# A change to a kernel

A Trainium2 kernel in raw Bass for eight cores. Each change is traced through the code before it is run; then its result is given, and at the end why.

## The inputs

From the reference program:

~~~python
kernel_name = 'mk_seq_preln_d1_jaxref_r8_187753'
_drawn_inputs = setup_inputs
def setup_inputs(seed: int=0):
    np.random.seed(seed)
    _w = jnp.asarray
    def _L0_attn_setup():
        import jax, jax.numpy as jnp
        import numpy as np
        N, L, D_IN, H, HD, D_OUT = (4, 256, 128, 16, 64, 128)
        DIM = H * HD
        key = jax.random.key(seed)
        ks = jax.random.split(key, 5)
        s_in = 1.0 / np.sqrt(D_IN)
        s_d = 1.0 / np.sqrt(DIM)
        return {'data': jax.random.normal(ks[0], (N, L, D_IN), jnp.float32), 'W_qkv': jax.random.uniform(ks[1], (D_IN, 3 * DIM), jnp.float32, -s_in, s_in), 'b_qkv': jax.random.uniform(ks[2], (3 * DIM,), jnp.float32, -s_in, s_in), 'W_out': jax.random.uniform(ks[3], (DIM, D_OUT), jnp.float32, -s_d, s_d), 'b_out': jax.random.uniform(ks[4], (D_OUT,), jnp.float32, -s_d, s_d)}
    _L0_attn_in = _L0_attn_setup()
    def _L0_ffn_setup():
        import jax, jax.numpy as jnp
        import numpy as np
        E = 8
        H = 128
        M = 256
        K = 2
        SE = 1
        BSZ, SEQ = (2, 128)
        W_SCALE = 0.02
        key = jax.random.key(seed)
        ks = jax.random.split(key, 9)
        return {'x': jax.random.normal(ks[0], (BSZ, SEQ, H), jnp.float32), 'gate_w': jax.random.normal(ks[1], (E, H), jnp.float32) * W_SCALE, 'beta': jnp.zeros((E,), jnp.float32), 'gate_proj_w': jax.random.normal(ks[2], (E, H, M), jnp.float32) * W_SCALE, 'up_proj_w': jax.random.normal(ks[3], (E, H, M), jnp.float32) * W_SCALE, 'down_proj_w': jax.random.normal(ks[4], (E, M, H), jnp.float32) * W_SCALE, 'shared_gate_w': jax.random.normal(ks[5], (SE, H, M), jnp.float32) * W_SCALE, 'shared_up_w': jax.random.normal(ks[6], (SE, H, M), jnp.float32) * W_SCALE, 'shared_down_w': jax.random.normal(ks[7], (SE, M, H), jnp.float32) * W_SCALE}
    _L0_ffn_in = _L0_ffn_setup()
    _d = {'L0_attn_data': _L0_attn_in['data'], 'L0_attn_W_qkv': _L0_attn_in['W_qkv'], 'L0_attn_b_qkv': _L0_attn_in['b_qkv'], 'L0_attn_W_out': _L0_attn_in['W_out'], 'L0_attn_b_out': _L0_attn_in['b_out'], 'L0_ffn_gate_w': _L0_ffn_in['gate_w'], 'L0_ffn_beta': _L0_ffn_in['beta'], 'L0_ffn_gate_proj_w': _L0_ffn_in['gate_proj_w'], 'L0_ffn_up_proj_w': _L0_ffn_in['up_proj_w'], 'L0_ffn_down_proj_w': _L0_ffn_in['down_proj_w'], 'L0_ffn_shared_gate_w': _L0_ffn_in['shared_gate_w'], 'L0_ffn_shared_up_w': _L0_ffn_in['shared_up_w'], 'L0_ffn_shared_down_w': _L0_ffn_in['shared_down_w']}
    _x0 = _d['L0_attn_data']
    _d['L0_attn_data'] = jax.random.normal(jax.random.fold_in(jax.random.key(seed), 1), (8, 512, 128), dtype=_x0.dtype)
    del _x0
    return _d
def setup_inputs(seed=0):
    import zlib
    import numpy as np
    out = dict(_drawn_inputs(seed))
    spreads = {'L0_ffn_beta': (0.0, 0.8)}
    factors = {'L0_attn_W_qkv': 3.154,
     'L0_attn_b_out': 3.063,
     'L0_ffn_gate_w': 8.0,
     'L0_ffn_gate_proj_w': 8.0,
     'L0_ffn_up_proj_w': 8.0,
     'L0_ffn_down_proj_w': 8.0,
     'L0_ffn_shared_gate_w': 6.906,
     'L0_ffn_shared_up_w': 6.82,
     'L0_ffn_shared_down_w': 6.831}
    for name, (base, spread) in spreads.items():
        noise = np.random.default_rng([zlib.crc32(name.encode()), seed]).standard_normal(out[name].shape)
        drawn = base * np.exp(spread * noise) if base else spread * noise
        out[name] = jnp.asarray(drawn.astype(out[name].dtype))
    for name, factor in factors.items():
        out[name] = (out[name] * factor).astype(out[name].dtype)
    return out
~~~

## The kernel

This version passes the check below. Parts that the changes do not touch are left out, as marked.

~~~python
from contextlib import ExitStack
import numpy as np
import concourse.bacc as bacc
import concourse.mybir as mybir
from concourse.bass_utils import run_bass_kernel_spmd
F32, F32R, F16, U32 = mybir.dt.float32, mybir.dt.float32r, mybir.dt.float16, mybir.dt.uint32
ALU, ACT, AX = mybir.AluOpType, mybir.ActivationFunctionType, mybir.AxisListType
NCORES = 8
P = 128
L = 512
D = 128
HD = 64
NPAIR = 8
DIM = 2 * HD * NPAIR
KT = L // P
NE, M = 8, 256
MT = M // P
NEXP = NE + 1
WE = 2 * M + MT * D
EPS = 1e-5
SCALE = float(HD) ** -0.5
SHIFT = 32.0
VD = 2 * HD + 1
RAW_SLOTS = 5
BIAS_AT = 2 * P
GATE_AT = BIAS_AT + 3 * NPAIR + 1
FIRST_COLS = GATE_AT + 2 * NE
def build_program():
    nc = bacc.Bacc("TRN2", target_bir_lowering=False, num_devices=NCORES)
    def given(name, shape):
        return nc.dram_tensor(name, shape, F32, kind="ExternalInput").ap()
# ... lines 32 to 38 left out
    out_t = nc.dram_tensor("out_t", (D, L), F32, kind="ExternalOutput").ap()
    ctx = ExitStack()
    with ctx:
        def sb(name, shape, dt):
            return ctx.enter_context(nc.sbuf_tensor(name, shape, dt))
        def sem(name):
            return ctx.enter_context(nc.semaphore(name))
        def sems(names):
            return [sem(n) for n in names.split()]
        def bank(name, cols=512):
            return ctx.enter_context(nc.psum_tensor(name, [P, cols], F32))
        def wait(eng, s, n):
            if n > 0:
                eng.wait_ge(s, n)
# ... lines 53 to 66 left out
        q1, q2, k1, k2 = (qk[:, :, :, j] for j in range(4))
        nat = sb("nat", [P, 2, 4, L], F32R)
        oT = sb("oT", [P, 2, L], F32R)
        kept = w_exp[:, NEXP - 3:, :, :].rearrange("p n s w -> p (n s w)")
# ... lines 71 to 83 left out
        first = sb("first_s", [P, FIRST_COLS], F32)
        bias, gate = first[:, BIAS_AT:GATE_AT], first[:, GATE_AT:]
        eps = sb("eps", [P, 1], F32)
        stats = sb("stats", [P, KT, 6], F32)
# ... lines 88 to 95 left out
        both = sb("both", [P, KT, 2, NE], F32)
        c_pad = wv[:, 0, 0:KT * P].rearrange("p (t r) -> p t r", t=KT)
        c_hl = c_pad[:, :, 0:2 * NE].rearrange("p t (s e) -> p t s e", s=2)
        sel16 = sb("sel16", [P, NE], F32)
        h_sp = qk[:, 0].rearrange("p h s q -> p (h s q)").rearrange("p (b s m q) -> p b s m q", b=2, s=2, m=MT)
        sl = e32[:, 0].rearrange("p (m q) -> p m q", m=MT)
        sc = e32[:, 1].rearrange("p (m q) -> p m q", m=MT)
        prob32 = prob[:, :, :, :, :].rearrange("p a b c d -> p (a b c d)").bitcast(F32)
        hf = prob32[:, 0:4 * L].rearrange("p (b m q) -> p b m q", b=2, m=MT)
        o_out = prob32[:, 6 * L:7 * L]
        cT = nat[:, 0, 0]
        sel = nat[:, 0, 1:3].rearrange("r j (e m) -> r (j e) m", m=P)
        o_chan = raw[:, (RAW_SLOTS - 1) * WE:(RAW_SLOTS - 1) * WE + L]
        qk_pair, ox_pair = bank("qk_bank", 2 * L), bank("ox_bank", 2 * L)
        qv_bank, k_bank = qk_pair[:, 0:L], qk_pair[:, L:]
        o_bank, x_bank = ox_pair[:, 0:L], ox_pair[:, L:]
        s_bank = [bank(f"scores{i}", 2 * L) for i in range(2)]
        quarter = [b[:, s * L:(s + 1) * L] for b in s_bank for s in range(2)]
        H = L // 2
        HALF = [slice(j * H, (j + 1) * H) for j in range(2)]
        HT = KT // 2
        LAST = NPAIR - 1
        KEPT = 4
        def o_at(u):
            return xn if u % 2 else o_sb
        def oT_at(u):
            return kept[:, u * 2 * L:(u + 1) * 2 * L].rearrange("p (s q) -> p s q", s=2) if u < KEPT else oT
        s_x = sems("x_in0 x_in1")
        s_xt = sem("xt_in")
        s_wr = sems("raw_qk0_in raw_qk1_in raw_v_in raw_qk_second_in raw_qk_rest_in raw_wo_in")
        s_cst, s_oz, s_sel, s_eps, s_stat, s_mv, s_lv, s_rstd, s_xn = sems("identity o_zeros selectors eps stats mean_var log_var rstd normalised")
        s_tr, s_xh, s_xl, s_x2 = sems("x_transposed x_hi x_lo residual_by_tokens")
        s_whi, s_wsp = sems("w_hi w_split")
        s_v, s_vh, s_vl, s_ones, s_k2 = sems("v_done v_hi v_lo v_ones k2_ones")
        s_q, s_k, s_kf, s_ot, s_y, s_mt = sems("q_done k_done first_copies ot_done y_done mt_done")
        s_mm, s_sm, s_pv, s_exp = sems("max_mm scores_done pv_done exp_done")
        s_qh, s_kh, s_oh, s_mr = sems("q_hi k_hi o_hi mrow")
        s_ql, s_kl, s_ol, s_mx, s_on, s_rec, s_ya, s_pl, s_pd = sems("q_lo k_lo o_lo maxed o_norm o_rec y_acc p_lo p_lo_vector")
        s_put = [sems(f"put_even{h} put_odd{h}") for h in range(2)]
        s_of, s_wo, s_xv, s_ph = sems("ones_first wo_lo x_hi_vector last_p_hi")
        s_mp = sems("m_put0 m_put1")
        s_er = sems(" ".join(f"raw_expert{i}" for i in range(RAW_SLOTS)))
        s_eh, s_el, s_ev = sems("expert_hi expert_lo expert_lo_vector")
        s_gs, s_lg, s_rt, s_sg, s_cz = sems("gate_split logits route_step route_exp c_zeros")
        s_rw, s_ct, s_cx = sems("router_weights c_transposed c_by_expert")
        s_oc, s_osp = sems("o_by_channels o_split")
        m_cb = sem("c_bcast")
        m_g, m_u, m_silu, m_sc, m_h, m_hh, m_hl, m_hv, m_dn = sems("g_done u_done silu scaled h_done h_hi h_lo h_lo_vector down_done")
        m_end = sem("last_down_done")
        s_o, s_out = sems("out_done out_put")
        PUT = 4 * 16
        def put_count(u):
            return PUT * ((u + 1) // 2)
        def split3(pe, out_ap, sta_hi, sta_lo, mov_hi, mov_lo, start=True, stop=True):
            pe.matmul(out_ap, sta_hi, mov_hi, start=start, stop=False)
            pe.matmul(out_ap, sta_hi, mov_lo, start=False, stop=False)
            return pe.matmul(out_ap, sta_lo, mov_hi, start=False, stop=stop)
        x2_bank = (qv_bank, quarter[3])
        xT_bank = (o_bank, quarter[1], quarter[1], o_bank)
        def ln_tiles(g):
            for i in range(HT):
                t = (g % 2) * HT + i
                yield t, (xn[:, t, :] if g < 2 else x2_bank[g % 2][:, i * D:(i + 1) * D])
        def ln_stats(dve, g):
            for t, src in ln_tiles(g):
                dve.bn_stats(stats[:, t, :], src).then_inc(s_stat, 1)
        def ln_aggr(dve, g):
            dve.wait_ge(s_stat, HT * (g + 1))
            for t, _ in ln_tiles(g):
                dve.bn_aggr(mv[:, t, :], stats[:, t, :]).then_inc(s_mv, 1)
        def ln_rstd(act, g):
            ts = slice((g % 2) * HT, (g % 2 + 1) * HT)
            act.wait_ge(s_mv, HT * (g + 1))
            act.activation(logvar[:, ts], mv[:, ts, 1], ACT.Ln, bias=eps[:, 0:1]).then_inc(s_lv, 1)
            act.wait_ge(s_lv, g + 1)
            act.activation(rstd[:, ts], logvar[:, ts], ACT.Exp, scale=-0.5).then_inc(s_rstd, 1)
        def ln_norm(dve, g):
            dve.wait_ge(s_rstd, g + 1)
            for t, src in ln_tiles(g):
                dve.tensor_scalar(xn[:, t, :], src, mv[:, t, 0:1], rstd[:, t:t + 1],
                                  ALU.subtract, ALU.mult).then_inc(s_xn, 1)
        def ln_transpose(pe, g):
            for i, (t, _) in enumerate(ln_tiles(g)):
                pe.wait_ge(s_xn, HT * g + i + 1)
                last = pe.transpose(xT_bank[g][:, i * P:(i + 1) * P], xn[:, t, :], ident[:, :])
            last.then_inc(s_tr, 1)
        def xT_high(act, g):
            act.wait_ge(s_tr, g + 1)
            act.activation(xT_hi[:, HALF[g % 2]], xT_bank[g][:, 0:H], ACT.Copy).then_inc(s_xh, 1)
        def xT_high_vector(dve):
            dve.wait_ge(s_tr, 4)
            dve.tensor_copy(xT_hi[:, HALF[1]], xT_bank[3][:, 0:H]).then_inc(s_xv, 1)
        def xT_low(dve, g):
            dve.wait_ge(s_xv, 1) if g == 3 else dve.wait_ge(s_xh, g + 1)
            dve.tensor_tensor(xT_lo[:, HALF[g % 2]], xT_bank[g][:, 0:H],
                              xT_hi[:, HALF[g % 2]].bitcast(F32), ALU.subtract).then_inc(s_xl, 1)
        FIRST, SECOND = 2, 4
        w_parts = [(wqk[:, 0, :, 0, :], wqk[:, 0, :, 1, :], first[:, 0:BIAS_AT].rearrange("p (s d) -> p s d", s=2)),
# ... lines 194 to 197 left out
                   (wo[:, :, 0, :], wo[:, :, 1, :], raw_wo)]
        def weight_hi(act, n):
            hi, _, src = w_parts[n]
            act.wait_ge(s_wr[n], 16)
            act.activation(hi, src, ACT.Copy).then_inc(s_whi, 1)
        def weight_lo(eng, n):
            hi, lo, src = w_parts[n]
            eng.wait_ge(s_whi, n + 1)
            eng.tensor_tensor(lo, src, hi.bitcast(F32), ALU.subtract).then_inc(s_wsp, 1)
        def wo_low(pool, j):
            hi, lo, src = w_parts[5]
            pool.wait_ge(s_whi, 6)
            rs = slice(j * NPAIR // 2, (j + 1) * NPAIR // 2)
            pool.tensor_tensor(lo[:, rs], src[:, rs], hi[:, rs].bitcast(F32), ALU.subtract).then_inc(s_wo, 1)
        def expert_hi(act, n):
            act.wait_ge(s_er[n % RAW_SLOTS], 16 * (n // RAW_SLOTS + 1))
            act.activation(w_exp[:, n, 0], raw_exp[n % RAW_SLOTS], ACT.Copy).then_inc(s_eh, 1)
        def expert_lo(eng, n, part=slice(0, WE)):
            eng.wait_ge(s_eh, n + 1)
            return eng.tensor_tensor(w_exp[:, n, 1, part], raw_exp[n % RAW_SLOTS][:, part],
                                     w_exp[:, n, 0, part].bitcast(F32), ALU.subtract)
        def load_expert(sp, n):
            if n < RAW_SLOTS - 1:
                sp.wait_ge(s_wsp, 4 if n == 0 else 5)
            elif n < RAW_SLOTS:
                sp.wait_ge(s_wo, 2)
            else:
                sp.wait_ge(s_el, n - RAW_SLOTS + 1)
            sp.dma_start(raw_exp[n % RAW_SLOTS], exp_in[n]).then_inc(s_er[n % RAW_SLOTS], 16)
        VCHUNKS, VH, VT = 8, 4, 2
        def v_chunk(i):
            heads, tiles = (i // 2) * VH, (i % 2) * VT
            return slice(heads, heads + VH), slice(tiles, tiles + VT)
        def v_bank(i):
            return (o_bank, x_bank)[i] if i < 2 else x_bank
        def v_bank4(i):
            return v_bank(i)[:, :].rearrange("p (t h d) -> p t h d", t=VT, d=HD)
        def v_at(i, part):
            hs, ts = v_chunk(i)
            return v_hl[:, ts, hs, (slice(0, HD), slice(HD + 1, VD))[part]]
        def max_pair(u, j):
            if u == 0:
                return (s_bank[0], s_bank[1], qk_pair, qk_pair)[j]
            return ox_pair if j == 0 or (j == 2 and u < LAST) else qk_pair
        def mt_at(u, h=0):
            if u == 0:
                return (quarter[2][0:1, :], qv_bank[0:HD + 1, :])[h]
            return k_bank[0:2 * KT, 0:P]
        def piece(i):
            return i // 2, i % 2
        LOW_VECTOR = [4 * LAST - 1, 4 * LAST, 4 * LAST + 3]
        def wait_low(eng, n):
            if n in LOW_VECTOR:
                eng.wait_ge(s_pd, LOW_VECTOR.index(n) + 1)
            else:
                eng.wait_ge(s_pl, n + 1 - sum(m < n for m in LOW_VECTOR))
        tail_o_bank = (o_bank, k_bank, o_bank, quarter[1])
        tail_ot_bank = (quarter[0], k_bank)
        def keep_warm(pe, bank, times):
            for _ in range(times):
                pe.transpose(bank[:, 0:P], ident[:, :], ident[:, :])
        def qk_bank(u, s):
            return (o_bank, x_bank)[s] if u == 1 else (qv_bank, k_bank)[s]
        def pe_qk(pe, u):
            pe.wait_ge(s_wsp, u + 1 if u < FIRST else 4 if u < SECOND else 5)
            for s in range(2):
                w = wqk[:, u, s]
                if s == 1 and u > 1:
                    pe.wait_ge(s_mr, u + 1)
                split3(pe, qk_bank(u, s), w[:, 0], w[:, 1], xT_hi, xT_lo).then_inc((s_q, s_k)[s], 1)
        def pe_v(pe, i):
            hs, ts = v_chunk(i)
            cols = slice(hs.start * HD, hs.stop * HD)
            for j in range(VT):
                t = slice((ts.start + j) * P, (ts.start + j + 1) * P)
                last = split3(pe, v_bank(i)[:, j * VH * HD:(j + 1) * VH * HD], xT_hi[:, t], xT_lo[:, t],
                              wv[:, 0, cols], wv[:, 1, cols])
            last.then_inc(s_v, 1)
        def pe_max_first(pe, h, j):
            hs = slice(h * HD, (h + 1) * HD)
            for i in range(2):
                t = 2 * j + i
                pe.matmul(max_pair(0, 2 * h + j)[:, i * L:(i + 1) * L], nat[hs, 0, 0, t * P:(t + 1) * P], nat[hs, 0, 2, :],
                          start=True, stop=True).then_inc(s_mm, 1)
        def pe_max(pe, u, j):
            for h in range(2):
                hs = slice(h * HD, (h + 1) * HD)
                pe.matmul(max_pair(u, j)[:, h * L:(h + 1) * L], nat[hs, u % 2, 0, j * P:(j + 1) * P], nat[hs, u % 2, 2, :],
                          start=True, stop=True).then_inc(s_mm, 1)
        def pe_mt_first(pe, h):
            for t in range(KT):
                last = pe.transpose(mt_at(0, h)[:, t * P:(t + 1) * P], o_sb[:, t, 0:(1, HD + 1)[h]], ident[:, :])
            last.then_inc(s_mt, 1)
        def pe_mt(pe, u):
            pe.wait_ge(s_mx, 4 * u + 4)
            pe.transpose(mt_at(u), mx[:, :, :], ident[:, :]).then_inc(s_mt, 1)
        def scores_first_at(i):
            h, half = piece(i)
            return h, slice(h * HD, (h + 1) * HD), half, [s_bank[i % 2][:, j * L:(j + 1) * L] for j in range(2)]
        def pe_scores_first(pe, i):
            h, hs, half, dst = scores_first_at(i)
            wait(pe, s_exp, i - 1)
            for j in range(2):
                ts = slice((2 * half + j) * P, (2 * half + j + 1) * P)
                split3(pe, dst[j], nat[hs, 0, 2, ts], nat[hs, 0, 3, ts], nat[hs, 0, 0, :], nat[hs, 0, 1, :], stop=False)
        def pe_shift_first(pe, i):
            h, hs, half, dst = scores_first_at(i)
            pe.wait_ge(s_mr, h + 1)
            for j in range(2):
                last = pe.matmul(dst[j], ones_first[hs, :], m_first[hs, :], start=False, stop=True)
            last.then_inc(s_sm, 1)
        def pe_scores(pe, u, i):
# ... lines 310 to 313 left out
            R = HD + 1
            tiles, qs = (range(HT * half, HT * (half + 1)), slice(0, L)) if u < LAST else (range(KT), HALF[half])
            for at, t in enumerate(tiles):
                ts = slice(t * P, (t + 1) * P)
# ... lines 318 to 322 left out
        def pe_pv(pe, u, h, qs, bank=o_bank, first=0):
            for q in qs:
                dst = bank[:, (q - first) * (HD + 1):(q - first + 1) * (HD + 1)]
                for t in range(KT):
                    hi = prob[:, 0, h, t, q * P:(q + 1) * P]
                    lo = prob[:, 1, h, t, q * P:(q + 1) * P]
                    v = v_hl[:, t, 2 * u + h, :]
                    pe.matmul(dst, hi, v[:, 0:HD + 1], start=(t == 0), stop=False)
                    pe.matmul(dst[:, 0:HD], hi, v[:, HD + 1:], start=False, stop=False)
                    last = pe.matmul(dst, lo, v[:, 0:HD + 1], start=False, stop=(t == KT - 1))
            return last
        def pe_pv_first(pe, u, h):
            for i in range(2):
                wait_low(pe, 4 * u + 2 * h + i)
            if h == 0:
                pe.wait_ge(s_vl, 2 * (u // 2) + 2)
            if (u, h) != (LAST - 1, 1):
                wait(pe, s_on, 2 * u + h)
        def ot_bank(u):
            return x_bank if u < LAST - 2 else qv_bank
        def pe_ot(pe, u):
            pe.wait_ge(s_on, 2 * u + 2)
            for t in range(KT):
                last = pe.transpose(ot_bank(u)[:, t * P:(t + 1) * P], o_at(u)[:, t, :], ident[:, :])
            last.then_inc(s_ot, 1)
        def pe_y(pe, u):
            pe.wait_ge(s_ol, u + 1)
            o = oT_at(u)
            last = split3(pe, x_bank[:, :], wo[:, u, 0], wo[:, u, 1], o[:, 0], o[:, 1], start=(u == KEPT), stop=(u == LAST - 1))
            if u >= KEPT:
                last.then_inc(s_y, 1)
        def pe_unit_first(pe):
            pe_qk(pe, 0)
            keep_warm(pe, quarter[3], 5)
            pe.wait_ge(s_qh, 1)
            pe.wait_ge(s_kh, 1)
            pe_max_first(pe, 0, 0)
            pe_max_first(pe, 0, 1)
            pe_qk(pe, 1)
            pe.wait_ge(s_mx, 2)
            pe_mt_first(pe, 0)
            pe.wait_ge(s_ql, 1)
            pe.wait_ge(s_kf, 1)
            pe_max_first(pe, 1, 0)
            pe.wait_ge(s_kl, 1)
            pe.wait_ge(s_of, 3)
            pe_scores_first(pe, 0)
            pe_shift_first(pe, 0)
            pe.wait_ge(s_mx, 3)
            pe_max_first(pe, 1, 1)
            pe.wait_ge(s_qh, 2)
            pe.wait_ge(s_kh, 2)
            pe.wait_ge(s_kf, 3)
            pe_max(pe, 1, 0)
            pe_scores_first(pe, 1)
            pe_shift_first(pe, 1)
            pe.wait_ge(s_mx, 4)
            pe_mt_first(pe, 1)
            pe.wait_ge(s_mx, 5)
            pe_max(pe, 1, 2)
            pe_scores_first(pe, 2)
            pe.wait_ge(s_mr, 2)
            pe_max(pe, 1, 1)
            pe_shift_first(pe, 2)
            pe.wait_ge(s_wsp, 3)
            pe.wait_ge(s_mx, 6)
            pe_v(pe, 0)
            pe_v(pe, 1)
            pe.wait_ge(s_mx, 7)
            pe_max(pe, 1, 3)
            pe_scores_first(pe, 3)
            pe_shift_first(pe, 3)
            pe_mt(pe, 1)
            pe_qk(pe, 2)
            pe.wait_ge(s_vl, 2)
            pe_v(pe, 2)
            pe.wait_ge(s_ones, 1)
            pe_pv_first(pe, 0, 0)
            pe_pv(pe, 0, 0, range(KT)).then_inc(s_pv, 1)
            pe.wait_ge(s_k2, 1)
            pe_scores(pe, 1, 0)
        def pe_max_early(pe, u, v):
            pe.wait_ge(s_qh, v + 1)
            pe.wait_ge(s_kh, v + 1)
            pe.wait_ge(s_on, 2 * u - 1)
            if u == 1:
                pe.wait_ge(s_vl, 3)
            else:
                pe.wait_ge(s_ol, u - 1)
            pe_max(pe, v, 0)
        def pe_max_second(pe, v):
            pe.wait_ge(s_ql, v + 1)
            pe.wait_ge(s_kl, v + 1)
            pe_max(pe, v, 1)
        def pe_max_late(pe, u, v):
            pe.wait_ge(s_on, 2 * u)
            pe_max(pe, v, 2)
            pe.wait_ge(s_mx, 4 * v + 2)
            pe_max(pe, v, 3)
# ... lines 422 to 464 left out
        def pe_tail_pv(pe, h, j):
            n = 2 * h + j
            wait_low(pe, 4 * LAST + n)
            pe.wait_ge(s_on, 2 * LAST - 1 + n)
            pe_pv(pe, LAST, h, range(j * HT, (j + 1) * HT), tail_o_bank[n], j * HT).then_inc(s_pv, 1)
# ... lines 470 to 484 left out
        def pe_tail_ot(pe, j):
            pe.wait_ge(s_on, 2 * LAST + 3 + j)
            if j == 0:
                pe.wait_ge(s_exp, 4 * LAST + 3)
            for i in range(HT):
                last = pe.transpose(tail_ot_bank[j][:, i * P:(i + 1) * P], o_at(LAST)[:, j * HT + i, :], ident[:, :])
            last.then_inc(s_ot, 1)
        def pe_tail_x2(pe, j):
            pe.wait_ge(s_oc, j + 1)
            for i in range(HT):
                ts = slice((j * HT + i) * P, (j * HT + i + 1) * P)
                dst = x2_bank[j][:, i * D:(i + 1) * D]
                last = pe.matmul(dst, o_chan[:, ts], raw_wo[:, LAST], start=False, stop=(i == HT - 1))
            last.then_inc(s_x2, 1)
        def pe_tail(pe):
            pe_scores(pe, LAST, 1)
            pe.wait_ge(s_mr, LAST + 2)
            pe_pv_first(pe, LAST - 1, 1)
            pe_pv(pe, LAST - 1, 1, range(KT), k_bank).then_inc(s_pv, 1)
# ... lines 504 to 532 left out
            keep_warm(pe, quarter[2], 3)
        def act_hi(act, u, s):
            act.wait_ge((s_q, s_k)[s], u + 1)
            if u == 2:
                act.wait_ge(s_sm, 4)
            elif u > 2:
                for h in range(2):
                    act.wait_ge(s_put[h][u % 2], put_count(u - 2))
            act.activation(nat[:, u % 2, 2 * s], qk_bank(u, s), ACT.Identity,
                           bias=bias[:, s * NPAIR + u:s * NPAIR + u + 1]).then_inc((s_qh, s_kh)[s], 1)
        def act_copy(act, dst, u, s):
            b = s * NPAIR + u
            act.activation(dst, qk_bank(u, s), ACT.Identity, bias=bias[:, b:b + 1]).then_inc(s_kf, 1)
        def act_vh(act, i):
            act.wait_ge(s_v, i + 1)
            act.activation(v_at(i, 0), v_bank4(i), ACT.Copy).then_inc(s_vh, 1)
        def prob_at(u, i, part):
            h, half = piece(i)
            if u < LAST:
                return prob[:, part, h, HT * half:HT * (half + 1), :]
            return prob[:, part, h, :, HALF[half]]
        def by_tile(u, t):
            return t.rearrange("p (t q) -> p t q", t=HT if u < LAST else KT)
        def act_exp(act, u, i):
            n, h = 4 * u + i, piece(i)[0]
            act.wait_ge(s_sm, n + 1)
            if n >= 2:
                wait_low(act, n - 2)
            wait(act, s_pv, 2 * u + h - 1)
            act.activation(e32[:, i % 2, :], s_bank[i % 2][:, :], ACT.Exp, scale=SCALE)
            act.activation(prob_at(u, i, 0), by_tile(u, s_bank[i % 2][:, :]), ACT.Exp, scale=SCALE).then_inc(s_exp, 1)
        def act_exp_last(act):
            act.wait_ge(s_sm, 4 * NPAIR)
            wait_low(act, 4 * NPAIR - 3)
            act.activation(prob_at(LAST, 3, 0), by_tile(LAST, s_bank[1][:, :]), ACT.Exp, scale=SCALE).then_inc(s_ph, 1)
            act.activation(e32[:, 1, :], s_bank[1][:, :], ACT.Exp, scale=SCALE).then_inc(s_exp, 1)
        def p_low(eng, u, i):
            eng.wait_ge(s_exp, 4 * u + i + 1)
            lows = s_pd if 4 * u + i in LOW_VECTOR else s_pl
            eng.tensor_tensor(prob_at(u, i, 1), by_tile(u, e32[:, i % 2, :]), prob_at(u, i, 0), ALU.subtract).then_inc(lows, 1)
        def act_oh(act, u):
            act.wait_ge(s_ot, u + 1)
            wait(act, s_y, u - KEPT)
            act.activation(oT_at(u)[:, 0], ot_bank(u)[:, :], ACT.Identity,
                           bias=bias[:, 2 * NPAIR + u:2 * NPAIR + u + 1]).then_inc(s_oh, 1)
        def act_oc(act, j):
            act.wait_ge(s_ot, LAST + j + 1)
            act.wait_ge(s_el, RAW_SLOTS)
            act.activation(o_chan[:, HALF[j]], tail_ot_bank[j][:, 0:H], ACT.Identity,
                           bias=bias[:, 2 * NPAIR + LAST:2 * NPAIR + LAST + 1]).then_inc(s_oc, 1)
        def dve_ol(dve, u):
            dve.wait_ge(s_oh, u + 1)
            dve.scalar_tensor_tensor(out=oT_at(u)[:, 1], in0=ot_bank(u)[:, :], scalar=bias[:, 2 * NPAIR + u:2 * NPAIR + u + 1],
                                     in1=oT_at(u)[:, 0].bitcast(F32), op0=ALU.add, op1=ALU.subtract).then_inc(s_ol, 1)
        def dve_lo(dve, u, s):
            dve.wait_ge((s_qh, s_kh)[s], u + 1)
            dve.scalar_tensor_tensor(out=nat[:, u % 2, 2 * s + 1], in0=qk_bank(u, s),
                                     scalar=bias[:, s * NPAIR + u:s * NPAIR + u + 1],
                                     in1=nat[:, u % 2, 2 * s].bitcast(F32), op0=ALU.add,
                                     op1=ALU.subtract).then_inc((s_ql, s_kl)[s], 1)
        def dve_vl(dve, i):
            dve.wait_ge(s_vh, i + 1)
            dve.tensor_tensor(v_at(i, 1), v_bank4(i), v_at(i, 0), ALU.subtract).then_inc(s_vl, 1)
        def dve_max(dve, u, j, place=None):
            if j == 0 and u > 1:
                dve.wait_ge(s_mt, u + 1)
            dve.wait_ge(s_mm, 8 * u + 2 * (j if place is None else place) + 2)
            out = mx[:, :, j] if u > 0 else o_sb[:, (j % 2) * 2:(j % 2) * 2 + 2, (j // 2) * HD]
            dve.reduce_max(out, max_pair(u, j)[:, :].rearrange("p (b k) -> p b k", b=2), AX.X).then_inc(s_mx, 1)
        def dve_mr_first(dve, h):
            dve.wait_ge(s_mt, h + 1)
            row = slice(h * HD, h * HD + 1)
            dve.tensor_scalar(m_first[row, :], mt_at(0, h)[row, :], -1.0, SHIFT, ALU.mult, ALU.add).then_inc(s_mr, 1)
        def dve_mr(dve, u):
            dve.wait_ge(s_mt, u + 2)
            for h in range(2):
                wait(dve, s_mp[h], 16 * (u - 1))
            dve.tensor_scalar(m_row[:, :], mt_at(u), -1.0, SHIFT, ALU.mult, ALU.add).then_inc(s_mr, 1)
        def dve_norm(dve, u, h, src, ts, n):
            dve.wait_ge(s_pv, n + 1)
            wait(dve, s_on, n)
            o3 = src.rearrange("p (q d) -> p q d", d=HD + 1)
            tiles = ts.stop - ts.start
            dve.reciprocal(rec[:, ts].unsqueeze(2), o3[:, :, HD:HD + 1]).then_inc(s_rec, 1)
            dve.wait_ge(s_rec, n + 1)
            wait(dve, s_ot, u - 1)
            dve.tensor_tensor(o_at(u)[:, ts, h * HD:(h + 1) * HD], o3[:, :, 0:HD],
                              rec[:, ts].unsqueeze(2).to_broadcast([P, tiles, HD]), ALU.mult).then_inc(s_on, 1)
        def dve_norm_head(dve, u, h, bank=o_bank):
            dve_norm(dve, u, h, bank[:, 0:KT * (HD + 1)], slice(0, KT), 2 * u + h)
        def dve_ya(dve):
            dve.wait_ge(s_y, LAST - KEPT)
            dve.wait_ge(s_xt, 16)
            for j in range(2):
                dve.scalar_tensor_tensor(out=yT[:, HALF[j]], in0=x_bank[:, HALF[j]], scalar=bias[:, 3 * NPAIR:],
                                         in1=yT[:, HALF[j]], op0=ALU.add, op1=ALU.add).then_inc(s_ya, 1)
        def dve_unit_first(dve):
            dve_lo(dve, 0, 0)
            dve.wait_ge(s_oz, 1)
            for j in range(2):
                dve_max(dve, 0, j)
            dve.wait_ge(s_of, 3)
            dve_mr_first(dve, 0)
            for j in range(2, 4):
                dve_max(dve, 0, j)
            dve_max(dve, 1, 0)
            dve_mr_first(dve, 1)
            for place, j in enumerate((2, 1, 3)):
                dve_max(dve, 1, j, place + 1)
            dve_vl(dve, 0)
            dve_mr(dve, 1)
            dve_vl(dve, 1)
            dve.wait_ge(s_ql, 2)
            dve.wait_ge(s_kl, 2)
            dve_lo(dve, 2, 0)
            dve_vl(dve, 2)
            dve_norm_head(dve, 0, 0)
            dve_lo(dve, 2, 1)
        def dve_unit(dve, u):
            v, w = u + 1, u + 2
            dve_max(dve, v, 0)
            dve_max(dve, v, 1)
            dve_norm_head(dve, u - 1, 1)
            dve_max(dve, v, 2)
            dve_max(dve, v, 3)
            dve_vl(dve, u + 2)
            dve_mr(dve, v)
            dve_norm_head(dve, u, 0)
            dve_ol(dve, u - 1)
            for s in range(2):
                dve_lo(dve, w, s)
        def dve_unit_last(dve):
            u, v = LAST - 1, LAST
            for j in range(2):
                dve_max(dve, v, j)
            dve_norm_head(dve, u - 1, 1)
            for j in range(2, 4):
                dve_max(dve, v, j)
            dve_mr(dve, v)
            dve_norm_head(dve, u, 0)
            p_low(dve, u, 3)
            dve_ol(dve, u - 1)
        def dve_tail_norm(dve, h, j):
            dve_norm(dve, LAST, h, tail_o_bank[2 * h + j][:, 0:HT * (HD + 1)], slice(j * HT, (j + 1) * HT), 2 * LAST + 2 * h + j)
# ... lines 677 to 695 left out
        def put(sp, u, h):
            sp.wait_ge(s_ql, u + 1)
            sp.wait_ge(s_kh, u + 1)
            if u > 2:
                sp.wait_ge(s_sm, 4 * (u - 2) + 2 * h + 2)
            A, B = slice(0, HD), slice(HD, P)
            src, par = (A, B)[h], u % 2
            sp.dma_start(qk[A, par, h, 0:3].bitcast(F32), nat[src, par, 0:3].bitcast(F32)).then_inc(s_put[h][par], 16)
            sp.dma_start(k2[A, par, h].bitcast(F32), nat[src, par, 2].bitcast(F32)).then_inc(s_put[h][par], 16)
            sp.dma_start(qk[B, par, h, 0].bitcast(F32), nat[src, par, 0].bitcast(F32)).then_inc(s_put[h][par], 16)
            sp.wait_ge(s_kl, u + 1)
            sp.dma_start(qk[B, par, h, 2].bitcast(F32), nat[src, par, 3].bitcast(F32)).then_inc(s_put[h][par], 16)
        def put_m(sp, u, h):
            sp.wait_ge(s_mr, u + 2)
            sp.dma_start(q2[HD:HD + 1, u % 2, h, :].bitcast(F32), m_row[h * KT:(h + 1) * KT, :].bitcast(F32)).then_inc(s_mp[h], 16)
        g_bank, u_bank = quarter[0:2], quarter[2:4]
# ... lines 712 to 715 left out
        def logits(pe, j):
            for t in range(j * HT, (j + 1) * HT):
                ts = slice(t * P, (t + 1) * P)
                last = split3(pe, k_bank[:, t * NE:(t + 1) * NE], xT_hi[:, ts], xT_lo[:, ts], gsp[:, 0, :], gsp[:, 1, :])
            return last
        def bcast(pe, n):
            pe.wait_ge(s_sel, 2)
            pe.wait_ge(s_cx, 1)
            wait(pe, m_sc, MT * (n - 2))
            pe.matmul(c_bank[n % 2], sel[:, n - 1], cT, start=True, stop=True).then_inc(m_cb, 1)
        def wait_split(pe, n):
            if n in LATE:
                pe.wait_ge(s_ev, 2 * (LATE.index(n) + 1))
            else:
                pe.wait_ge(s_el, n + 1)
        def up_gate(pe, n, k, cols=slice(0, L)):
            g = slice(k * P, (k + 1) * P)
            wait(pe, m_silu, MT * (n - 1) + k + 1)
            return split3(pe, g_bank[k][:, cols], w_exp[:, n, 0, g], w_exp[:, n, 1, g], xT_hi[:, cols], xT_lo[:, cols])
        def up_value(pe, n, k, cols=slice(0, L)):
            u = slice(M + k * P, M + (k + 1) * P)
            wait(pe, m_h, MT * (n - 1) + k + 1)
            return split3(pe, u_bank[k][:, cols], w_exp[:, n, 0, u], w_exp[:, n, 1, u], xT_hi[:, cols], xT_lo[:, cols])
# ... lines 739 to 756 left out
        def up_first(pe):
            wait_split(pe, 0)
            up_gate(pe, 0, 0, HALF[0])
            pe.wait_ge(s_xl, 4)
            logits(pe, 1).then_inc(s_lg, 1)
            up_gate(pe, 0, 0, HALF[1]).then_inc(m_g, 1)
            up_value(pe, 0, 0).then_inc(m_u, 1)
            up_gate(pe, 0, 1).then_inc(m_g, 1)
            up_value(pe, 0, 1).then_inc(m_u, 1)
        def down_half(pe, n, k, bank, cols, start, stop):
            hs, d = h_sp[:, n % 2], slice(2 * M + k * D, 2 * M + (k + 1) * D)
            if n < NEXP - 1:
                wait_h_low(pe, n, k)
            pe.matmul(bank[:, cols], w_exp[:, n, 0, d], hs[:, 0, k, cols], start=start, stop=False)
            pe.matmul(bank[:, cols], w_exp[:, n, 0, d], hs[:, 1, k, cols], start=False, stop=False)
            return pe.matmul(bank[:, cols], w_exp[:, n, 1, d], hs[:, 0, k, cols], start=False, stop=stop)
        def down(pe, n):
# ... lines 774 to 777 left out
            else:
# ... lines 779 to 782 left out
                for j in range(2):
                    pe.wait_ge(m_hv, 1) if j == 0 else pe.wait_ge(m_hl, END + 3)
                    down_half(pe, n, 1, end_bank[j], HALF[j], False, True).then_inc(m_end, 1)
        def h_high(act, n, k):
            act.wait_ge(m_h, MT * n + k + 1)
            wait(act, m_dn, n - 1)
            act.activation(h_sp[:, n % 2, 0, k], hf[:, n % 2, k], ACT.Copy).then_inc(m_hh, 1)
        def h_low(eng, n, k):
            eng.wait_ge(m_hh, MT * n + k + 1)
            hs = h_sp[:, n % 2]
            eng.tensor_tensor(hs[:, 1, k], hf[:, n % 2, k], hs[:, 0, k].bitcast(F32), ALU.subtract).then_inc(m_hl, 1)
        def wait_h_low(eng, n, k):
            wait(eng, m_hl, MT * n + k + 1)
        END = MT * (NEXP - 1)
        def end_high(act, k, j):
            act.wait_ge(m_h, END + k + 1 + k * j)
            if k + j == 0:
                act.wait_ge(m_dn, NEXP - 2)
            act.activation(h_sp[:, (NEXP - 1) % 2, 0, k, HALF[j]], hf[:, (NEXP - 1) % 2, k, HALF[j]], ACT.Copy).then_inc(m_hh, 1)
        def end_low(eng, k, j, done):
            eng.wait_ge(m_hh, END + 2 * k + j + 1)
            hs = h_sp[:, (NEXP - 1) % 2]
            eng.tensor_tensor(hs[:, 1, k, HALF[j]], hf[:, (NEXP - 1) % 2, k, HALF[j]], hs[:, 0, k, HALF[j]].bitcast(F32),
                              ALU.subtract).then_inc(done, 1)
        EARLY = LAST - 1
        LATE = range(EARLY, NEXP)
        with nc.Block() as block:
            @block.sync
            def _(sp):
                for j in range(2):
                    ts = slice(j * HT, (j + 1) * HT)
                    sp.dma_start(xn[:, ts, :], x_in[j]).then_inc(s_x[j], 16)
                sp.dma_start(first[:, :], first_in).then_inc(s_wr[0], 16)
                sp.dma_start(raw_qk[:, 1:FIRST], wqk_in[0]).then_inc(s_wr[1], 16)
                for j in range(2):
                    sp.wait_ge(s_x[j], 16)
                sp.wait_ge(s_wr[0], 16)
                sp.dma_start(raw_v, wv_in).then_inc(s_wr[2], 16)
                sp.dma_start(raw_qk[:, FIRST:SECOND], wqk_in[1]).then_inc(s_wr[3], 16)
                sp.dma_start(raw_qk[:, SECOND:], wqk_in[2]).then_inc(s_wr[4], 16)
                sp.dma_start(raw_wo, wo_in).then_inc(s_wr[5], 16)
                sp.dma_start(yT[:, :], xt_in).then_inc(s_xt, 16)
                for h in range(2):
# ... lines 826 to 837 left out
                for j in range(2):
                    sp.wait_ge(s_o, j + 1)
                    sp.dma_start(out_t[:, HALF[j]], o_out[:, HALF[j]]).then_inc(s_out, 16)
                sp.wait_ge(s_out, 32)
            @block.gpsimd
            def _(pool):
# ... lines 844 to 851 left out
                pool.wait_ge(s_cst, 2)
                pool.tensor_tensor(sel16[:, :], ident[:, 0:NE], ident[:, NE:2 * NE], ALU.add).then_inc(s_sel, 1)
                pool.memset(w_exp[:, NEXP - 1, 0, 0:P + L].bitcast(F32), 0.0).then_inc(s_of, 1)
                pool.wait_ge(s_of, 1)
# ... lines 856 to 860 left out
                pool.wait_ge(s_kf, 1)
                pool.tensor_tensor(nat[:, 0, 3], k_first, nat[:, 0, 2].bitcast(F32), ALU.subtract).then_inc(s_kl, 1)
                weight_lo(pool, 2)
                pool.wait_ge(s_kf, 2)
                pool.wait_ge(s_ql, 1)
                pool.tensor_tensor(nat[:, 1, 1], q_second, nat[:, 1, 0].bitcast(F32), ALU.subtract).then_inc(s_ql, 1)
                pool.wait_ge(s_kf, 3)
                pool.tensor_tensor(nat[:, 1, 3], k_second, nat[:, 1, 2].bitcast(F32), ALU.subtract).then_inc(s_kl, 1)
                p_low(pool, 0, 0)
                weight_lo(pool, 3)
                for i in range(1, 4):
                    p_low(pool, 0, i)
                weight_lo(pool, 4)
                pool.wait_ge(s_wr[0], 16)
                pool.tensor_copy(gsp[:, 0, :], gate[:, 0:NE]).then_inc(s_gs, 1)
                pool.wait_ge(s_gs, 2)
                pool.tensor_tensor(gsp[:, 1, :], gate[:, 0:NE], gsp[:, 0, :].bitcast(F32), ALU.subtract).then_inc(s_gs, 1)
                for u in range(1, LAST):
                    for i in range(4):
# ... lines 880 to 899 left out
                pool.wait_ge(s_osp, 1)
                pool.tensor_tensor(oT[:, 1], o_chan, oT[:, 0].bitcast(F32), ALU.subtract).then_inc(s_osp, 1)
                pool.wait_ge(s_rw, 1)
                for n in range(NEXP - 1):
# ... lines 904 to 909 left out
            def _(dve):
# ... lines 911 to 921 left out
                xT_low(dve, 1)
                dve.wait_ge(s_wr[0], 16)
                dve_unit_first(dve)
                for u in range(1, LAST - 1):
# ... lines 926 to 929 left out
                def step(ins):
                    ins.then_inc(s_rt, 1)
                    steps[0] += 1
                    return steps[0]
                def by_expert(t):
                    return t.unsqueeze(1).to_broadcast([P, KT, NE])
                def scaled(n, k):
                    dve.wait_ge(m_silu, MT * n + k + 1)
                    dve.wait_ge(m_cb, n)
                    wait(dve, m_h, MT * (n - 1) + k + 1 if n > 1 else 0)
                    dve.tensor_tensor(sc[:, k], c_bank[n % 2], sl[:, k], ALU.mult).then_inc(m_sc, 1)
                def product(n, k):
                    dve.wait_ge(m_u, MT * n + k + 1)
                    dve.wait_ge(m_sc, MT * (n - 1) + k + 1) if n > 0 else dve.wait_ge(m_silu, k + 1)
                    wait_h_low(dve, n - 2, k)
                    dve.tensor_tensor(hf[:, n % 2, k], u_bank[k], (sc if n > 0 else sl)[:, k], ALU.mult).then_inc(m_h, 1)
                dve.wait_ge(s_gs, 3)
                dve.wait_ge(s_sg, 1)
                n = step(dve.tensor_tensor(zb, lg_bank, by_expert(gate[:, NE:]), ALU.add))
                dve.wait_ge(s_rt, n)
                for t in range(KT):
# ... lines 951 to 953 left out
                for t in range(KT):
                    n = step(dve.max_index(idx[:, t, :], top[:, t, :], zb[:, t, :]))
                half = step(dve.tensor_scalar(cw, sig, 0.5, 0.5, ALU.mult, ALU.add))
                dve.wait_ge(s_rt, n)
                n = step(dve.tensor_copy(tmp, idx[:, :, :]))
# ... lines 959 to 961 left out
                dve.wait_ge(s_rt, n)
                n = step(dve.tensor_tensor(mask, both[:, :, 0, :], both[:, :, 1, :], ALU.add))
                dve.wait_ge(s_rt, n)
                n = step(dve.tensor_tensor(cw, cw, mask, ALU.mult))
# ... lines 966 to 968 left out
                dve.wait_ge(s_rt, n)
                dve.tensor_tensor(c_hl[:, :, 1, :], cw, c_hl[:, :, 0, :].bitcast(F32), ALU.subtract).then_inc(s_rw, 1)
                def late_low(i):
                    part = slice(i % 2 * (WE // 2), (i % 2 + 1) * (WE // 2))
                    expert_lo(dve, LATE[i // 2], part).then_inc(s_ev, 1)
                product(0, 1)
                dve.wait_ge(s_ct, 1)
                dve.tensor_copy(cT, ct_bank).then_inc(s_cx, 1)
                for n in range(1, NEXP):
                    scaled(n, 0)
                    product(n, 0)
                    scaled(n, 1)
                    if n < NEXP - 1:
                        product(n, 1)
                    if n <= 2 * len(LATE):
                        late_low(n - 1)
                dve.wait_ge(m_u, MT * NEXP)
                dve.wait_ge(m_sc, MT * (NEXP - 1))
                for j in range(2):
                    dve.tensor_tensor(hf[:, (NEXP - 1) % 2, 1, HALF[j]], u_bank[1][:, HALF[j]], sc[:, 1, HALF[j]],
                                      ALU.mult).then_inc(m_h, 1)
                end_low(dve, 1, 0, m_hv)
                dve.wait_ge(m_dn, NEXP - 1)
                dve.tensor_tensor(yT[:, :], y_bank[:, :], yT[:, :], ALU.add).then_inc(s_ya, 1)
                dve.wait_ge(s_ya, 3)
                for j in range(2):
                    dve.wait_ge(m_end, j + 1)
                    dve.tensor_tensor(o_out[:, HALF[j]], end_bank[j][:, HALF[j]], yT[:, HALF[j]], ALU.add).then_inc(s_o, 1)
            @block.scalar
            def _(act):
                act.preload_act_table_set("natural_log_exp_and_others")
                act.wait_ge(s_eps, 1)
                for g in range(2):
                    ln_rstd(act, g)
                xT_high(act, 0)
                weight_hi(act, 0)
                xT_high(act, 1)
                act.wait_ge(s_wr[0], 16)
                for s in range(2):
                    act_hi(act, 0, s)
                act_copy(act, k_first, 0, 1)
                weight_hi(act, 1)
                weight_hi(act, 2)
                act_hi(act, 1, 0)
                act_copy(act, q_second, 1, 0)
                act_hi(act, 1, 1)
                act_copy(act, k_second, 1, 1)
                act_exp(act, 0, 0)
                weight_hi(act, 3)
                act.wait_ge(s_kl, 1)
                act_exp(act, 0, 1)
                weight_hi(act, 4)
                act_exp(act, 0, 2)
                for i in range(2):
                    act_vh(act, i)
                act_exp(act, 0, 3)
                act_hi(act, 2, 0)
                act_vh(act, 2)
                act_hi(act, 2, 1)
                act_exp(act, 1, 0)
                for u in range(1, LAST):
                    act_exp(act, u, 1)
                    if u == 1:
                        weight_hi(act, 5)
                    expert_hi(act, u - 1)
                    act_exp(act, u, 2)
                    if u + 2 < VCHUNKS:
                        act_vh(act, u + 2)
                    act_exp(act, u, 3)
                    act_oh(act, u - 1)
                    if u + 2 < NPAIR:
                        for s in range(2):
                            act_hi(act, u + 2, s)
                    if u + 1 < LAST:
                        act_exp(act, u + 1, 0)
# ... lines 1044 to 1056 left out
                def silu(n, k):
                    act.wait_ge(m_g, MT * n + k + 1)
                    if n > 1:
                        act.wait_ge(m_sc, MT * (n - 2) + k + 1)
                    elif n == 1:
                        act.wait_ge(m_h, k + 1)
                    act.activation(sl[:, k], g_bank[k], ACT.Silu).then_inc(m_silu, 1)
# ... lines 1064 to 1109 left out
_PROGRAM = {}
def kernel(L0_attn_data, L0_attn_W_qkv, L0_attn_b_qkv, L0_attn_W_out, L0_attn_b_out, L0_ffn_gate_w,
# ... lines 1112 to 1115 left out
    def partition_first(a):
        return a.reshape(-1, P, *a.shape[1:]).swapaxes(0, 1)
    wqk = w_qkv[:, :2 * DIM].reshape(D, 2, NPAIR, P).transpose(0, 2, 1, 3)
    bias = np.concatenate([b_qkv.reshape(3 * NPAIR, P).T, np.asarray(L0_attn_b_out).reshape(D, 1)], axis=1)
    gate = np.concatenate([np.asarray(L0_ffn_gate_w).T, np.broadcast_to(np.asarray(L0_ffn_beta), (P, NE))], axis=1)
    every = [np.concatenate([np.asarray(s), np.asarray(r)]) for s, r in (
# ... lines 1122 to 1138 left out
~~~

## The check

Each version is built for the chip and then run in the instruction-level simulator with its race detector on. The run must end, and the outputs must be finite and agree with the reference within bounds. A version can fail by a data race, a semaphore race, a deadlock, NaN or inf, wrong values, a read of memory that it has not written, or a refusal by the build. The simulator fills memory that was never written with NaN and refuses most reads of bytes that still belong to an earlier tile.

## Change 1, to the kernel above

~~~diff
--- before.py
+++ after.py
@@ -129,7 +129,7 @@
         s_v, s_vh, s_vl, s_ones, s_k2 = sems("v_done v_hi v_lo v_ones k2_ones")
         s_q, s_k, s_kf, s_ot, s_y, s_mt = sems("q_done k_done first_copies ot_done y_done mt_done")
         s_mm, s_sm, s_pv, s_exp = sems("max_mm scores_done pv_done exp_done")
-        s_qh, s_kh, s_oh, s_mr = sems("q_hi k_hi o_hi mrow")
+        s_qa, s_qh, s_kh, s_oh, s_mr = sems("first_q_hi q_hi k_hi o_hi mrow")
         s_ql, s_kl, s_ol, s_mx, s_on, s_rec, s_ya, s_pl, s_pd = sems("q_lo k_lo o_lo maxed o_norm o_rec y_acc p_lo p_lo_vector")
         s_put = [sems(f"put_even{h} put_odd{h}") for h in range(2)]
         s_of, s_wo, s_xv, s_ph = sems("ones_first wo_lo x_hi_vector last_p_hi")
@@ -260,7 +260,7 @@
             return (o_bank, x_bank)[s] if u == 1 else (qv_bank, k_bank)[s]
         def pe_qk(pe, u):
             pe.wait_ge(s_wsp, u + 1 if u < FIRST else 4 if u < SECOND else 5)
-            for s in range(2):
+            for s in (1, 0) if u == 0 else (0, 1):
                 w = wqk[:, u, s]
                 if s == 1 and u > 1:
                     pe.wait_ge(s_mr, u + 1)
@@ -354,9 +354,10 @@
         def pe_unit_first(pe):
             pe_qk(pe, 0)
             keep_warm(pe, quarter[3], 5)
+            pe.wait_ge(s_kh, 1)
+            pe.wait_ge(s_qa, 1)
+            pe_max_first(pe, 0, 0)
             pe.wait_ge(s_qh, 1)
-            pe.wait_ge(s_kh, 1)
-            pe_max_first(pe, 0, 0)
             pe_max_first(pe, 0, 1)
             pe_qk(pe, 1)
             pe.wait_ge(s_mx, 2)
@@ -627,7 +628,11 @@
                 dve.scalar_tensor_tensor(out=yT[:, HALF[j]], in0=x_bank[:, HALF[j]], scalar=bias[:, 3 * NPAIR:],
                                          in1=yT[:, HALF[j]], op0=ALU.add, op1=ALU.add).then_inc(s_ya, 1)
         def dve_unit_first(dve):
-            dve_lo(dve, 0, 0)
+            for j in range(2):
+                dve.wait_ge((s_qa, s_qh)[j], 1)
+                low = dve.scalar_tensor_tensor(out=nat[:, 0, 1, HALF[j]], in0=qk_bank(0, 0)[:, HALF[j]], scalar=bias[:, 0:1],
+                                               in1=nat[:, 0, 0, HALF[j]].bitcast(F32), op0=ALU.add, op1=ALU.subtract)
+            low.then_inc(s_ql, 1)
             dve.wait_ge(s_oz, 1)
             for j in range(2):
                 dve_max(dve, 0, j)
@@ -1000,14 +1005,16 @@
                 act.wait_ge(s_eps, 1)
                 for g in range(2):
                     ln_rstd(act, g)
+                weight_hi(act, 0)
                 xT_high(act, 0)
-                weight_hi(act, 0)
                 xT_high(act, 1)
-                act.wait_ge(s_wr[0], 16)
-                for s in range(2):
-                    act_hi(act, 0, s)
+                act_hi(act, 0, 1)
+                act.wait_ge(s_q, 1)
+                for j in range(2):
+                    act.activation(nat[:, 0, 0, HALF[j]], qk_bank(0, 0)[:, HALF[j]], ACT.Identity,
+                                   bias=bias[:, 0:1]).then_inc((s_qa, s_qh)[j], 1)
+                weight_hi(act, 1)
                 act_copy(act, k_first, 0, 1)
-                weight_hi(act, 1)
                 weight_hi(act, 2)
                 act_hi(act, 1, 0)
                 act_copy(act, q_second, 1, 0)
~~~

### Trace

1. Hunks in order.
 - Semaphore list: adds `s_qa` ("first_q_hi").
 - `pe_qk`: for u = 0 the loop runs s = 1, then s = 0, so `k_bank` is filled before `qv_bank`. Other u are unchanged.
 - `pe_unit_first`: waits `s_kh` 1 and `s_qa` 1, then `pe_max_first(0, 0)`, then `s_qh` 1, then `pe_max_first(0, 1)`.
 - `dve_unit_first`: `dve_lo(dve, 0, 0)` becomes two half-width operations on `qv_bank` into `nat[:, 0, 1]`, waiting on `s_qa` then `s_qh`, with one `s_ql` increment on the second.
 - Scalar queue: `weight_hi(act, 0)` moves ahead of `xT_high(act, 0)`; the `s_wr[0]` wait goes; K high comes first; Q high is written in two halves with `s_qa` and `s_qh`; `weight_hi(act, 1)` moves ahead of the `k_first` copy.

2. Semaphore `s_qa`. It is created by the `sems(...)` helper in a list of five names for five targets. It has one increment (ScalarE, j = 0) and waits for 1 on PE and DVE. No other increment can satisfy either wait. The value of `s_qh` after pair 0 is still 1, so `s_qh` 2 for pair 1 and the later `u + 1` counts hold. `s_ql` also gets exactly one increment, from `low.then_inc(s_ql, 1)`.

3. `pe_qk(pe, 0)`. The wait `s_wsp` 1 stands before the loop. s = 1 writes `qk_bank(0, 1)` = `k_bank` and increments `s_k`; s = 0 writes `qv_bank` and increments `s_q`. The tuple `(s_q, s_k)[s]` follows s, so the counts go to the right names. `split3` keeps start on its first matmul, and each product has a whole bank of its own. The inner `if s == 1 and u > 1` is off for u = 0. Could the K high read collide with the Q matmuls? ScalarE reads `k_bank` while PE writes `qv_bank`; `qk_pair` is 2·L fp32 = 4 KiB, so these are two different 2 KiB banks. No conflict there.

4. Is `bias` still ordered without `act.wait_ge(s_wr[0], 16)`? `weight_hi(act, 0)` contains `act.wait_ge(s_wr[n], 16)` with n = 0 on the same queue, and it runs earlier than any bias read. `bias` is part of `first`, filled by that one DMA. On DVE the line `dve.wait_ge(s_wr[0], 16)` stands just before `dve_unit_first(dve)`. That is covered.

5. Could moving `weight_hi(act, 0)` lock up? It needs only the `first` DMA, which sync issues with no wait in front of it. `s_whi` still counts parts in the order 0, 1, 2, so `weight_lo`'s `n + 1` remains right. `weight_hi(act, 1)` before `act_copy(k_first, 0, 1)` needs only `s_wr[1]`, whose DMA has no wait before it either. `s_kf` 1 arrives a little later. PE waits for it after `pe_qk(pe, 1)`, which needs `s_wsp` 2 and so `s_whi` 2, now reached earlier. No cycle appears in the printed lines. The lines with the initial DVE and PE work are left out, but neither move adds a ScalarE dependency on them beyond `s_tr`, which existed before.

6. PE reads of the halves. `pe_max_first(0, 0)` uses t = 0, 1, that is stationary columns 0:128 and 128:256 of `nat[hs, 0, 0]`, exactly `HALF[0]` = 0:256. Its moving operand is all of `nat[hs, 0, 2, :]`, covered by `s_kh` 1. `pe_max_first(0, 1)` uses t = 2, 3, columns 256:512, covered by `s_qh` 1. The outputs go to `s_bank[0]` and `s_bank[1]`. `keep_warm` wrote `quarter[3]` on the same engine. The SBUF data are in place.

7. The halved ScalarE writes: j = 0 reads `qv_bank[:, 0:256]` and increments `s_qa`; j = 1 reads `qv_bank[:, 256:512]` and increments `s_qh`. Bias column 0 is what `act_hi(act, 0, 0)` used, since s·NPAIR + u = 0. The destination is SBUF in F32R as before. Nothing holds j = 1 back: it follows j = 0 directly on the ScalarE queue.

8. The halved DVE reads. j = 0 waits only for `s_qa` 1, then runs with `in0=qk_bank(0, 0)[:, HALF[0]]`. One PSUM input and one SBUF tensor input are legal. What is ScalarE doing at that time? `s_qa` fires when its first half completes, and its second half, a read of `qk_bank(0, 0)[:, HALF[1]]`, is the next instruction. The question is whether those two reads share a bank. `qv_bank` is `qk_pair[:, 0:L]`, 512 fp32 = 2048 bytes = one bank; the halves are bytes 0:1024 and 1024:2048 of it, on all 128 partitions. They share it in all four quadrants.

9. Is there an order between them? DVE j = 0 waits on `s_qa`, which ScalarE raises before its j = 1. ScalarE j = 1 waits for nothing from DVE. DVE reaches `s_qh` only before its own j = 1. So DVE's first-half read and ScalarE's second-half read are unordered. The Trainium skill's page on PSUM says two different engines on one bank and quadrant at once raise a collision, ScalarE read with VectorE read included, even with disjoint columns.

10. Is overlap merely theoretical? DVE's earlier visible work, `xT_low(dve, 1)`, must finish before the Q matmuls have their operands, so DVE is parked at `s_qa` when it fires. A 256-element ScalarE operation costs roughly 186 ns plus 0.833·256, about 400 ns with more for the pointer bias, so it is in flight as DVE starts. Overlap is the normal case.

11. Did the passing version have this pairing? There `dve_lo(dve, 0, 0)` waited for `s_qh` after the single full-bank read. ScalarE then went to `k_bank`, and K's low part was made by the Pool queue from the `k_first` copy, so DVE never read `k_bank` beside it. Elsewhere `dve.wait_ge(s_sg, 1)` precedes the `zb` addition from `lg_bank`, although that addition takes no printed sigmoid result. This is consistent with keeping two readers apart on one bank. The change drops such a separation.

12. Remaining places. DVE's second half waits `s_qh` 1; ScalarE then moves to `weight_hi(act, 1)` in SBUF and the `k_bank` copy, so that one is separate. `pe_max_first(pe, 1, 0)` overwrites `qk_pair` after `s_ql` 1 and `s_kf` 1. VectorE is strict FIFO and `s_ql` sits on the later operation; `s_kf` 1 lies behind both ScalarE reads of `qv_bank`. The reuse is protected. Values of `nat[:, 0, 1]` are the same as before, half by half, if the reads return correctly.

13. Weighing. Waits, counts, operand forms and SBUF coverage all close. The one fault is `qv_bank`: DVE's `HALF[0]` read beside ScalarE's `HALF[1]` read, the same bank and quadrants, with no ordering edge. Its bytes are disjoint and both are reads, so whether it is reported rests on bank conflicts between readers being checked. The forecast is a PSUM bank conflict, reported as a race early in the first pair.

Verdict before the run: it fails with a data race (chance of passing: 17 in 100).

### Result

The version failed with a data race.

~~~text
PsumBankConflict: PSUM bank conflict (core 0): DVE READ(qk_bank) and the earlier Activation READ(qk_bank) both use PSUM bank 0, partitions 0-31, and nothing orders them: the earlier instruction is Activation instruction #10 and engine DVE is only synchronized with Activation instructions through #9.
Prior Instruction I-914 : ACT Activation out=[dt.float32r@nat_set+256:[[4096, 128], [1, 256]]] in=[dt.float32@qk_bank_set+256:[[1024, 128], [1, 256]], dt.float32@first_s_set+256:[[297, 128], [1, 1]], 1, 0] func=ActivationFunctionType.Identity  update:S[q_hi]++1
Current Instruction I-414 : DVE TensorScalarPtr wait:S[first_q_hi]>=1 out=[dt.float32r@nat_set+512:[[4096, 128], [1, 256]]] in=[dt.float32@qk_bank_set:[[1024, 128], [1, 256]], dt.float32@first_s_set+256:[[297, 128], [1, 1]], dt.float32@nat_set:[[4096, 128], [1, 256]]] op0=AluOpType.add reverse0=False op1=AluOpType.subtract reverse1=False apply_transpose=False is_tensor_scalar_addr=False is_scalar_tensor_tensor=True is_tensor_tensor_scan=False negate_second_output=False 
~~~

## Trying a fix

Steps 8 and 9 of the trace found this fault. DVE I-414 reads `qv_bank` columns 0:256 after `first_q_hi`, while Activation #10 (I-914, offset 256) is unordered. The DVE loop must wait for `s_qh` before either read; the ScalarE split and the PE wait on `s_qa` stay.

~~~diff
--- before.py
+++ after.py
@@ -630,5 +630,5 @@
         def dve_unit_first(dve):
             for j in range(2):
-                dve.wait_ge((s_qa, s_qh)[j], 1)
+                dve.wait_ge(s_qh, 1)
                 low = dve.scalar_tensor_tensor(out=nat[:, 0, 1, HALF[j]], in0=qk_bank(0, 0)[:, HALF[j]], scalar=bias[:, 0:1],
                                                in1=nat[:, 0, 0, HALF[j]].bitcast(F32), op0=ALU.add, op1=ALU.subtract)
~~~

`s_qh` 1 comes from ScalarE's second half, behind the first on the same queue, so both DVE reads follow both ScalarE reads of bank 0. ScalarE then goes to SBUF and `k_bank`. No count changes, `s_ql` still gets one increment, and `s_qh` needs nothing that DVE does at or behind this wait, so no cycle is added. `s_qa` keeps its PE wait. A second fault behind the first, in the reordered K, Q and weight work or in left-out lines, is the remaining risk. Chance of passing: 90 in 100.

The patched version passed the check.

The pass confirms that moving the first DVE wait to `s_qh` closes the reported conflict; the patched version was not run on a chip. The patch cures the fault with a real order. It gives up the overlap of DVE's first-half read with ScalarE's second, so the DVE split no longer gives an earlier start; PE keeps its start on `s_qa`. The wait for `s_qh` before either read is not the only cure: a new semaphore raised by DVE's first half and awaited by ScalarE before j = 1 would also order the two reads.

## Why change 1 failed

The deciding rule, from the Trainium skill's page on PSUM and enforced by the check: two engines may not use one bank and 32-partition quadrant at once, reads at disjoint columns included. Before the change, `dve_lo(dve, 0, 0)` waited for `s_qh`, raised by ScalarE's single full-bank read.

A chip would be harmed when the reads overlap: the page measures the collision error and mostly wrong data for colliding readers. This kernel was not run on one.

The trace in hindsight. The forecast was right. Steps 8 and 9 decided it, and the message settles the doubt in step 13 about whether reads against reads are checked.

Step 10 estimates timing; the overlap on a chip was not run, and the finding does not need it. Step 11's remark on `s_sg` infers an intent from a wait whose increment is left out. Step 5 rests partly on left-out startup lines. The patched version keeps the reordered `pe_qk`, the moved weight copies, the split ScalarE writes and the two DVE halves, and its pass is consistent with steps 3 to 7 and with step 12.

To carry over. When a PSUM read is split so that a second engine starts on the first part, check whether both parts lie in one 2 KiB bank and share a 32-partition quadrant, and whether the first engine's remaining read is ordered against the second engine's; disjoint columns and read-only access do not help.
